# A change to a kernel

A Trainium2 kernel in raw Bass. Each change is traced through the code before it is run; then its result is given, and at the end why.

## The kernel

This version passes the check below. Parts that the changes do not touch are left out, as marked.

~~~python
from contextlib import ExitStack
import concourse.bass as bass
from concourse import mybir
F32 = mybir.dt.float32
U8 = mybir.dt.uint8
BF16 = mybir.dt.bfloat16
F16 = mybir.dt.float16
I32 = mybir.dt.int32
U32 = mybir.dt.uint32
ALU = mybir.AluOpType
ACT = mybir.ActivationFunctionType
P = 128
# ... lines 13 to 15 left out
TOP_K_EXPERTS = 8
MASKED = -1e35
FLOOR = -1e30
REMOVED = -3e38
N_BANKS = 8
BANK = 512
SLOTS = 96
# ... lines 23 to 32 stand in the diff
    C = ctx_in.shape[2]
    NT = B * S // P
    HB = S // P
    NE0, _, GU = gate_up.shape
    I0 = GU // 2
    KC = D // P
    IC = I0 // P
    T = B * S
    NE, I1, _ = w_down.shape
    HALF = T // 2
    TE = HALF // NE0
    TOPK = max(1, int(S * TOP_K_RATIO))
    ROUNDS = -(-TOPK // 8)
    SIM_SCALE = 1.0 / (float(C // HEADS0) ** 0.5 * HEADS0)
    SCORE_SCALE = float(C) ** -0.5
# ... lines 48 to 60 stand in the diff
        def sem(name):
            return stack.enter_context(nc.semaphore(name))
        ident = sb("ident", [P, P])
        xs = sb("xs", [P, NT, D])
        ctx_rows = sb("ctx_rows", [P, NT, C])
        ctx_t = sb("ctx_t", [C, T])
# ... lines 67 to 69 left out
        proj_rows = sb("proj_t", [P, 4, T])
        proj_t = proj_rows[0:C]
        sim = sb("sim", [P, NT, S])
        work = sb("work", [P, NT, S])
        top8 = sb("top8", [P, NT, ROUNDS, 8])
        adj = sb("adj", [P, NT, S])
# ... lines 76 to 95 left out
        base = sb("base", [P, NT, D])
        xn = sb("xn", [P, NT, D])
        xn_t = sb("xn_t", [P, KC, T])
# ... lines 99 to 110 left out
        router = sb("router", [P, KC, NE])
        logits = sb("logits", [P, NT, NE])
        logits_left = sb("logits_left", [P, NT, NE])
        l_top = sb("l_top", [P, NT, TOP_K_EXPERTS])
        l_neg = sb("l_neg", [P, NT])
# ... lines 116 to 137 stand in the diff
        over_end = sb("over_end", [P, NE])
        list_scratch = sb("list_scratch", [P, 3, NE])
        row_id = sb("row_id", [P, 1])
        slot_row = sb("slot_row", [P, SUBS])
        expert_id = sb("expert_id", [P, NE])
        over_of = sb("over_of", [P, 4])
# ... lines 144 to 169 stand in the diff
        bank_filled = sem("bank_filled")
        evac = {who: sem(who + "_evac") for who in ("act", "dve")}
        tanh_ready = sem("tanh_ready")
        coef_ready = sem("coef_ready")
        dve_step = sem("dve_step")
        pen_step, pen_ready = sem("pen_step"), sem("pen_ready")
        sig_ready, adj_ready = sem("sig_ready"), sem("adj_ready")
        base_ready = sem("base_ready")
        var_ready, rstd_ready, shift_ready = sem("var_ready"), sem("rstd_ready"), sem("shift_ready")
        top8_ready, rest_ready = sem("top8_ready"), sem("rest_ready")
        ab_ready = sem("ab_ready")
        xn_ready = sem("xn_ready")
        h0_ready = sem("h0_ready")
        ebias_ready, exp_ready, dead_ready = sem("ebias_ready"), sem("exp_ready"), sem("dead_ready")
        l_neg_ready, e_ready, rw_ready = sem("l_neg_ready"), sem("e_ready"), sem("rw_ready")
        consts_ready, rows_ready, rows_cleared = sem("consts_ready"), sem("rows_ready"), sem("rows_cleared")
        x3_ready, x_rows_ready = sem("x3_ready"), sem("x_rows_ready")
        chosen_ready, place_ready, over_diag_ready, over_ready = sem("chosen_ready"), sem("place_ready"), sem("over_diag_ready"), sem("over_ready")
        placed = [sem(f"placed{b}") for b in range(B)]
        x_landed = [sem(f"x_landed{n}") for n in range(X_RING)]
        w_landed = [sem(f"w_landed{n}") for n in range(W_RING)]
        scattered = [sem(f"scattered{n}") for n in range(Y_RING)]
        xt_filled, xt_copied, gu_filled = sem("xt_filled"), sem("xt_copied"), sem("gu_filled")
# ... lines 193 to 200 stand in the diff
            fills.append((name, engine))
            return len(fills) - 1
        F_CTX, F_PROJ, F_SIM, F_SCORE = {}, {}, {}, {}
# ... lines 204 to 206 left out
        F_SIM[0], F_SIM[1] = add_fill("sim", "dve"), add_fill("sim", "act")
        F_CTX[1] = add_fill("ctx", "act")
        F_PROJ[0, 1], F_PROJ[1, 1] = add_fill("q0", "act"), add_fill("k0", "act")
        F_SIM[2], F_SIM[3] = add_fill("sim", "act"), add_fill("sim", "act")
# ... lines 211 to 253 left out
        F_OVER = add_fill("over", "dve")
# ... lines 255 to 258 left out
        def bank(i):
            return psum[:, i % N_BANKS, :]
# ... lines 261 to 263 left out
        def tiles_of(b):
            return range(0, NT) if b is None else range(b * HB, (b + 1) * HB)
# ... lines 266 to 274 left out
        def need(eng, semaphore, n):
            if not (isinstance(n, int) and n <= 0):
                eng.wait_ge(semaphore, n)
# ... lines 278 to 282 left out
        SCATTERED = [16 * SUBS * len(range(n, UNITS, Y_RING)) for n in range(Y_RING)]
        block = stack.enter_context(nc.Block())
        @block.sync
        def _(sp):
# ... lines 287 to 292 left out
            sp.dma_start(gates[:, 0:2], g_xattn.rearrange("(a n) -> a n", a=1).to_broadcast([P, 2])).then_inc(ld["gates"], 16)
            sp.dma_start(gates[:, 2:4], g_ffn.rearrange("(a n) -> a n", a=1).to_broadcast([P, 2])).then_inc(ld["gates"], 16)
            sp.dma_start(gates[:, 4:5], gamma_raw.to_broadcast([P, 1])).then_inc(ld["gates"], 16)
            sp.dma_start(mask_s8[:], mask_ss.rearrange("(h p) m -> p h m", p=P)).then_inc(ld["ms"], 16)
            sp.dma_start(mask_b8[:].rearrange("p b s -> p (b s)"), mask_bs.rearrange("(a b) s -> a (b s)", a=1).to_broadcast([P, B * S])).then_inc(ld["mb"], 16)
            for e in range(NE0):
                sp.dma_start(gu_w[:, e], gate_up[e].rearrange("(k p) n -> p k n", p=P)).then_inc(ld["gu"], 16)
# ... lines 300 to 309 stand in the diff
                sp.dma_start(wgu[:, n].rearrange("p k n -> p (k n)"), w_gate_up[(e + 1) % NE]).then_inc(w_landed[n], 16)
                sp.dma_start(wd[:, n], w_down[(e + 1) % NE]).then_inc(w_landed[n], 16)
            def load_rows(e):
                n = e % X_RING
                need(sp, xt_copied, e - X_RING + 1)
                sp.dma_start(x_slots[n][0:SLOTS].rearrange("p i d -> p (i d)"),
                             by_expert[e + 1, 0:CAP * ROW].rearrange("(p n) -> p n", p=SLOTS)).then_inc(x_landed[n], 16)
            emptied(sp, F_SCORE[B - 1])
            for e in range(W_RING):
                load_weights(e)
            total_over = load_over(sp)
            for b in range(B):
                sp.wait_ge(placed[b], 16 * HB * TOP_K_EXPERTS)
            for e in range(X_RING):
                load_rows(e)
            for e in range(UNITS):
                if e + W_RING <= UNITS:
                    load_weights(e + W_RING)
                if e + X_RING < UNITS:
                    load_rows(e + X_RING)
            with sp.Fori(0, total_over) as j:
                first = sp.value_load(over_first[0:1, bass.ds(j, 1)], min_val=0, max_val=NE * T)
                e = load_over_expert(sp, j + 1)
                sp.wait_ge(xt_copied, j + UNITS)
                sp.dma_start(x_slots[LAST_X][0:SLOTS].rearrange("p i d -> p (i d)"),
                             rows_dram[bass.ds(first, CAP)].rearrange("(p i) d -> p (i d)", p=SLOTS)).then_inc(over_x, 16)
                sp.wait_ge(y_filled, j + (UNITS + 1))
# ... lines 337 to 350 stand in the diff
            sp.wait_ge(stored, 16 * NT)
            sp.wait_ge(w_landed[LAST_W], total_over * 32 + LAST_W_LANDED)
            sp.sem_inc(over_begun, 1)
        @block.gpsimd
        def _(pool):
            pool.memset(ident[:], 0.0).then_inc(ident_zero, 1)
            pool.wait_ge(ident_zero, 1)
# ... lines 358 to 364 stand in the diff
            pool.memset(ones_f[:], 1.0).then_inc(consts_ready, 1)
            pool.iota(row_id[:], [[0, 1]], base=0, channel_multiplier=1, allow_small_or_imprecise_dtypes=True).then_inc(consts_ready, 1)
# ... lines 367 to 374 stand in the diff
            pool.tensor_scalar(pen_s[:], mask_s8[:], MASKED, None, ALU.mult).then_inc(pen_step, 1)
            pool.wait_ge(ld["mb"], 16)
            pool.tensor_scalar(pen_b[:], mask_b8[:], MASKED, None, ALU.mult).then_inc(pen_step, 1)
            pool.wait_ge(pen_step, 3)
            for b in range(B):
                for h in range(HB):
                    pool.tensor_tensor(pen[:, b * HB + h], pen_s[:, h], pen_b[:, b], ALU.add).then_inc(pen_ready, 1)
            def inverse_deviation(n, b):
                tiles, count = span(b), layernorm_count(n, b)
                pool.wait_ge(var_ready, count)
                pool.tensor_tensor(rstd[:, n, tiles], var_eps[:, n, tiles], minus_half[:, tiles], ALU.pow).then_inc(rstd_ready, 1)
                pool.wait_ge(rstd_ready, count)
                pool.tensor_tensor(shift[:, n, tiles], neg_mean[:, n, tiles], rstd[:, n, tiles], ALU.mult).then_inc(shift_ready, 1)
            def up_times_silu(half, experts):
                for e in experts:
# ... lines 390 to 393 left out
                    pool.tensor_tensor(h0_t[:, q % 2].rearrange("p i t -> p (i t)"), silu0[:, q % 2], up0[:, q % 2],
                                       ALU.mult).then_inc(h0_ready, 1)
# ... lines 396 to 398 left out
            pool.tensor_scalar(a_scale[:], rstd[:, 0], coef[:, 2:3], 1.0, ALU.mult, ALU.add).then_inc(ab_ready, 1)
            pool.tensor_scalar(a_shift[:], shift[:, 0], coef[:, 2:3], None, ALU.mult).then_inc(ab_ready, 1)
# ... lines 401 to 410 left out
            def place_rows(b, picked_from, picked_to):
                for n in range(picked_from, picked_to):
                    h, k = n // TOP_K_EXPERTS, n % TOP_K_EXPERTS
                    t = b * HB + h
# ... lines 415 to 420 stand in the diff
            PICKS = HB * TOP_K_EXPERTS
            place_rows(0, 0, 2)
            inverse_deviation(2, 2)
# ... lines 424 to 427 left out
            place_rows(0, 10, 13)
            inverse_deviation(3, 3)
            place_rows(0, 13, PICKS)
# ... lines 431 to 442 stand in the diff
                pool.wait_ge(y_ready, j + (UNITS + 1))
# ... lines 444 to 451 stand in the diff
                if i >= N_BANKS:
                    emptied(pe, i - N_BANKS)
            pe.wait_ge(ident_ready, 1)
            def transpose_ctx(half):
                begin(F_CTX[half])
                for t in range(NT // 2):
                    last = pe.transpose(bank(F_CTX[half])[0:C, t * P:(t + 1) * P], ctx_rows[:, half * (NT // 2) + t, :], ident[:])
                last.then_inc(bank_filled, 1)
            def project(w, half):
                i = F_PROJ[w, half]
                begin(i)
                pe.matmul(bank(i)[0:C, :], w_t[:, w, :], ctx_t[:, half * HALF:(half + 1) * HALF], start=True, stop=True).then_inc(bank_filled, 1)
# ... lines 464 to 496 left out
            def transpose_adj(b):
                i = F_ADJT[b]
                begin(i)
                pe.wait_ge(adj_ready, HB * (b + 1))
# ... lines 501 to 505 left out
            def transpose_normed(fill, rows, ready, b):
                i = fill[b]
                begin(i)
                pe.wait_ge(ready, HB * (b + 1))
# ... lines 510 to 523 left out
            def expert_gate_up0(q):
                half, e = q // NE0, q % NE0
# ... lines 526 to 585 left out
            def rank_rows(b):
# ... lines 587 to 589 left out
                for h in range(HB):
                    t = b * HB + h
                    at = bank(i)[:, h * NE:(h + 1) * NE]
                    for n in range(t):
# ... lines 594 to 600 stand in the diff
            transpose_y0(3)
            transpose_normed(F_XNT2, x_rows, x_rows_ready, 2)
            router_logits(2)
            transpose_normed(F_XNT2, x_rows, x_rows_ready, 3)
# ... lines 605 to 608 left out
            for t in range(NT):
                last = pe.matmul(bank(F_COUNT)[:, 0:NE], ones_b[:], chosen[:, t, :], start=t == 0, stop=t == NT - 1)
# ... lines 611 to 613 left out
            pe.matmul(bank(F_OVER)[:, 0:3 * P], ones_f[:], over_diag[:].rearrange("p n j -> p (n j)"), start=True, stop=True).then_inc(bank_filled, 1)
            emptied(pe, F_OVER)
            emptied(pe, F_LOGIT[B - 1])
            total_over = load_over(pe)
            def transpose_slots(e):
                n = e % X_RING
                pe.wait_ge(x_landed[n], 16 * (e // X_RING + 1))
# ... lines 621 to 653 left out
            with pe.Fori(0, total_over) as j:
                pe.wait_ge(over_x, j * 16 + 16)
                pe.wait_ge(xt_copied, j + UNITS)
                pe.sem_inc(over_begun, 1)
# ... lines 658 to 665 left out
                pe.sem_inc(over_begun, 1)
                for part in range(2):
                    for k in range(KC):
                        last = pe.matmul(psum[0:I1, 2 + LAST_TWO, part * CAP:(part + 1) * CAP], wgu[:, LAST_W, k, part * I1:(part + 1) * I1],
                                         x_slots_t[:, LAST_TWO, k, :], start=k == 0, stop=k == KC - 1)
                last.then_inc(gu_filled, 1)
                pe.wait_ge(h_ready, j + (UNITS + 1))
                pe.wait_ge(y_ready, j + UNITS)
                pe.sem_inc(over_begun, 1)
                for i in range(SUBS):
                    last = pe.matmul(psum[0:SLOTS, 4 + LAST_TWO, i * D:(i + 1) * D], h1_t[:, LAST_TWO, i * SLOTS:(i + 1) * SLOTS], wd[:, LAST_W, :],
                                     start=True, stop=True)
# ... lines 678 to 690 stand in the diff
                act.wait_ge(bank_filled, i + 1)
            def copy_ctx(half):
                filled(F_CTX[half])
                act.copy(ctx_t[:, half * HALF:(half + 1) * HALF], bank(F_CTX[half])[0:C, :]).then_inc(evac["act"], 1)
            def copy_projection(w, half):
                i = F_PROJ[w, half]
                filled(i)
                dst = proj_t[:, w, half * HALF:(half + 1) * HALF]
                if w < 2:
                    act.copy(dst, bank(i)[0:C, :]).then_inc(evac["act"], 1)
                else:
                    act.activation(dst, bank(i)[0:C, :], ACT.Identity, bias=bias1[:, w - 2:w - 1]).then_inc(evac["act"], 1)
            def copy_scaled(dst, fill, b, scale):
                filled(fill[b])
                act.mul(dst[:, span(b)].rearrange("p h s -> p (h s)"), bank(fill[b]), scale).then_inc(evac["act"], 1)
# ... lines 706 to 716 left out
            for b in range(B):
                emptied(act, F_SIM[b])
                act.activation(adj[:, span(b)], sim[:, span(b)], ACT.Sigmoid).then_inc(sig_ready, 1)
# ... lines 720 to 726 left out
            for t in range(NT):
                act.activation(base[:, t], xs[:, t], ACT.Identity, bias=a_shift[:, t:t + 1], scale=a_scale[:, t:t + 1]).then_inc(base_ready, 1)
            def normalise(n, b):
                act.wait_ge(shift_ready, layernorm_count(n, b))
                for t in tiles_of(b):
                    dst, ready = (x_rows[:, t, 0:D], x_rows_ready) if n == 3 else (xn[:, t], xn_ready)
                    act.activation(dst, xs[:, t], ACT.Identity, bias=shift[:, n, t:t + 1], scale=rstd[:, n, t:t + 1]).then_inc(ready, 1)
# ... lines 734 to 738 left out
            def evacuate_down(q):
                filled(F_DOWN[q])
                half, e = q // NE0, q % NE0
# ... lines 742 to 745 left out
            def silu_and_up0(q):
# ... lines 747 to 749 left out
                act.activation(silu0[:, q % 2], bank(F_GATE[q])[:, 0:IC * TE], ACT.Silu).then_inc(evac["act"], 1)
                filled(F_UP[q])
                act.copy(up0[:, q % 2], bank(F_UP[q])[:, 0:IC * TE]).then_inc(evac["act"], 1)
            def exp_scores(b):
                for t in tiles_of(b):
                    act.wait_ge(ebias_ready, t + 1)
                    act.activation(work[:, t], work[:, t], ACT.Exp, bias=exp_bias[:, t:t + 1], scale=rstd[:, 2, t:t + 1],
                                   accum_out=row_sum[:, t:t + 1]).then_inc(exp_ready, 1)
            def copy_logits(b):
                filled(F_LOGIT[b])
                act.copy(logits[:, span(b)].rearrange("p h n -> p (h n)"), bank(F_LOGIT[b])[:, 0:HB * NE]).then_inc(evac["act"], 1)
            def exp_logits(b):
                act.wait_ge(l_neg_ready, b + 1)
                for t in tiles_of(b):
                    act.activation(e_val[:, t], logits[:, t], ACT.Exp, bias=l_neg[:, t:t + 1]).then_inc(e_ready, 1)
# ... lines 765 to 783 left out
            act.preload_act_table(ACT.Silu)
# ... lines 785 to 788 left out
            silu_and_up0(NE0 + 2)
            evacuate_down(NE0 + 1)
            normalise(3, 1)
            evacuate_xnt(F_XNT2, False, 0)
            evacuate_xnt(F_XNT2, False, 1)
            silu_and_up0(2 * NE0 - 1)
            copy_logits(0)
            copy_logits(1)
            evacuate_down(2 * NE0 - 2)
            evacuate_down(2 * NE0 - 1)
            act.preload_act_table(ACT.Exp)
            exp_logits(0)
            exp_logits(1)
            exp_scores(2)
            exp_scores(3)
            finish_x3(0)
            finish_x3(1)
            normalise(3, 2)
            evacuate_xnt(F_XNT2, False, 2)
# ... lines 808 to 811 left out
            exp_logits(2)
            copy_logits(3)
            exp_logits(3)
            finish_x3(3)
            act.preload_act_table(ACT.Silu)
            total_over = load_over(act)
            def silu_gate(e):
                act.wait_ge(gu_filled, e + 1)
                need(act, h_ready, e - 1)
                act.activation(silu1[:, e % 2], psum[0:I1, 2 + e % 2, 0:CAP], ACT.Silu).then_inc(silu1_ready, 1)
            def copy_y(e):
# ... lines 823 to 829 stand in the diff
                    copy_y(e - 1)
            copy_y(UNITS - 1)
            with act.Fori(0, total_over) as j:
                act.wait_ge(gu_filled, j + (UNITS + 1))
                act.wait_ge(h_ready, j + UNITS)
# ... lines 835 to 841 stand in the diff
            def link(ins):
                steps[0] += 1
                ins.then_inc(dve_step, 1)
                dve.wait_ge(dve_step, steps[0])
            def filled(i):
                dve.wait_ge(bank_filled, i + 1)
            def statistics(n, b):
                tiles, both = tiles_of(b), span(b)
                for t in tiles:
                    last = dve.bn_stats(stats[:, t], xs[:, t])
                link(last)
# ... lines 853 to 856 left out
                dve.tensor_scalar(var_eps[:, n, both], mv[:, n, both, 1], EPS, None, ALU.add).then_inc(var_ready, 1)
            filled(F_W)
            dve.tensor_copy(w_t[:].rearrange("p w c -> p (w c)"), bank(F_W)[0:C, 0:4 * C]).then_inc(evac["dve"], 1)
            filled(F_PROJ[1, 0])
            dve.tensor_copy(proj_t[:, 1, 0:HALF], bank(F_PROJ[1, 0])[0:C, :]).then_inc(evac["dve"], 1)
            filled(F_SIM[0])
            dve.tensor_scalar(sim[:, 0:HB, :].rearrange("p h s -> p (h s)"), bank(F_SIM[0]), SIM_SCALE, None,
                              ALU.mult).then_inc(evac["dve"], 1)
            def keep_top(b):
                emptied(dve, F_SIM[b])
                tiles = range(b * HB, (b + 1) * HB)
                for r in range(ROUNDS):
                    for t in tiles:
                        if r:
                            dve.wait_ge(rest_ready, t % HB + 1 + HB * ((ROUNDS - 1) * b + r - 1))
                        dve.max(top8[:, t, r], (work if r else sim)[:, t]).then_inc(top8_ready, 1)
                    if r < ROUNDS - 1:
                        for t in tiles:
                            dve.wait_ge(top8_ready, t % HB + 1 + HB * (ROUNDS * b + r))
                            dve.match_replace(work[:, t], top8[:, t, r], (work if r else sim)[:, t], REMOVED).then_inc(rest_ready, 1)
                dve.wait_ge(top8_ready, HB * ROUNDS * (b + 1))
                dve.wait_ge(sig_ready, b + 1)
                for t in tiles:
                    kth = top8[:, t, (TOPK - 1) // 8, (TOPK - 1) % 8:(TOPK - 1) % 8 + 1]
                    dve.scalar_tensor_tensor(out=adj[:, t], in0=sim[:, t], scalar=kth, in1=adj[:, t], op0=ALU.is_ge,
                                             op1=ALU.mult).then_inc(adj_ready, 1)
# ... lines 883 to 889 left out
            def mix_adjacencies(b):
                two = span(b)
                filled(F_ADJT[b])
                dve.tensor_tensor(adj[:, two].rearrange("p h s -> p (h s)"), adj[:, two].rearrange("p h s -> p (h s)"),
                                  bank(F_ADJT[b]), ALU.add).then_inc(evac["dve"], 1)
                emptied(dve, F_ADJT[b])
                dve.wait_ge(base_ready, HB * (b + 1))
                link(dve.scalar_tensor_tensor(out=xs[:, two], in0=adj[:, two], scalar=coef[:, 1:2], in1=base[:, two],
                                              op0=ALU.mult, op1=ALU.add))
            def add_layer0(b):
                filled(F_YT[b])
                dve.scalar_tensor_tensor(out=xs[:, span(b)].rearrange("p h s -> p (h s)"), in0=bank(F_YT[b]),
                                         scalar=tg[:, 2:3], in1=xs[:, span(b)].rearrange("p h s -> p (h s)"),
                                         op0=ALU.mult, op1=ALU.add).then_inc(evac["dve"], 1)
                emptied(dve, F_YT[b])
            def masked_scores(b):
                tiles = tiles_of(b)
# ... lines 907 to 915 left out
                for t in tiles:
                    dve.scalar_tensor_tensor(out=exp_bias[:, t:t + 1], in0=row_max[:, t:t + 1], scalar=-1.0,
                                             in1=rstd[:, 2, t:t + 1], op0=ALU.mult, op1=ALU.mult).then_inc(ebias_ready, 1)
            def add_softmax(b):
                tiles, both = tiles_of(b), span(b)
# ... lines 921 to 923 left out
                dve.wait_ge(exp_ready, tiles.stop)
# ... lines 925 to 931 left out
                dve.sem_inc(dead_ready, 1)
            def choose_experts(b):
                tiles, both = tiles_of(b), span(b)
                emptied(dve, F_LOGIT[b])
                for t in tiles:
                    last = dve.max(l_top[:, t], logits[:, t])
                link(last)
                dve.tensor_scalar(l_neg[:, both], l_top[:, both, 0], -1.0, None, ALU.mult).then_inc(l_neg_ready, 1)
                for t in tiles:
                    last = dve.match_replace(logits_left[:, t], l_top[:, t], logits[:, t], REMOVED)
                link(last)
                dve.tensor_scalar(chosen[:, both], logits_left[:, both], REMOVED / 2, None, ALU.is_lt).then_inc(chosen_ready, 1)
# ... lines 944 to 955 stand in the diff
                emptied(dve, F_RANK[b])
                link(dve.tensor_tensor(place[:, both], place[:, both], chosen[:, both], ALU.mult))
                for t in tiles:
                    last = dve.max(place8[:, t], place[:, t])
                link(last)
                dve.tensor_scalar(place_at[:, both], place8[:, both], -1.0, None, ALU.add).then_inc(place_ready, 1)
            def router_weights(b):
                tiles, both = tiles_of(b), span(b)
                dve.wait_ge(e_ready, tiles.stop)
                dve.wait_ge(chosen_ready, b + 1)
                for t in tiles:
                    last = dve.scalar_tensor_tensor(out=e_val[:, t], in0=chosen[:, t], scalar=1.0, in1=e_val[:, t], op0=ALU.mult,
                                                    op1=ALU.mult, accum_out=e_sum[:, t:t + 1])
# ... lines 969 to 983 stand in the diff
                statistics(1, b)
            keep_top(2)
            mix_adjacencies(2)
# ... lines 987 to 994 left out
            emptied(dve, F_SCORE[B - 1])
            masked_scores(0)
            masked_scores(1)
            for b in (0, 1):
                add_softmax(b)
# ... lines 1000 to 1006 stand in the diff
                statistics(2, b)
            masked_scores(2)
            masked_scores(3)
            for b in (2, 3):
# ... lines 1011 to 1020 stand in the diff
            dve.tensor_scalar(n_over[:], bank(F_COUNT)[:, 0:NE], 1.0, -1.0, ALU.max, ALU.add).then_inc(evac["dve"], 1)
            emptied(dve, F_COUNT)
            link(dve.tensor_scalar(n_over_i[:, 0], n_over[:], 683.0, None, ALU.mult))
            link(dve.tensor_scalar(n_over_i[:, 1], n_over_i[:, 0], 17, None, ALU.arith_shift_right))
            link(dve.tensor_copy(n_over[:], n_over_i[:, 1]))
            link(dve.tensor_scalar(n_over[:, 0:1], n_over[:, 0:1], 1.0, None, ALU.add))
            link(dve.tensor_tensor_scan(over_end[:], n_over[:], zeros[:], 0.0, ALU.add, ALU.add))
            dve.tensor_copy(over_total[0:1, 0:1], over_end[0:1, NE - 1:NE])
            link(dve.tensor_scalar(list_scratch[:, 0], over_end[:], row_id[:], 0.0, ALU.is_le, ALU.add, accum_out=over_of[:, 0:1]))
            link(dve.scalar_tensor_tensor(out=list_scratch[:, 1], in0=over_end[:], scalar=row_id[:], in1=n_over[:],
                                          op0=ALU.is_le, op1=ALU.mult, accum_out=over_of[:, 1:2]))
            link(dve.tensor_scalar(over_of[:, 0:1], over_of[:, 0:1], float(NE - 1), None, ALU.min))
            link(dve.tensor_tensor(over_of[:, 1:2], row_id[:], over_of[:, 1:2], ALU.subtract))
            link(dve.tensor_scalar(over_of[:, 3:4], over_of[:, 0:1], 0.0, None, ALU.is_gt))
            link(dve.tensor_tensor(over_of[:, 1:2], over_of[:, 1:2], over_of[:, 3:4], ALU.add))
            link(dve.tensor_scalar(over_of[:, 1:2], over_of[:, 1:2], float(CAP), None, ALU.mult))
            link(dve.scalar_tensor_tensor(out=list_scratch[:, 2], in0=expert_id[:], scalar=over_of[:, 0:1], in1=counts[:],
                                          op0=ALU.is_equal, op1=ALU.mult, accum_out=over_of[:, 2:3]))
            link(dve.tensor_tensor(over_of[:, 2:3], over_of[:, 2:3], over_of[:, 1:2], ALU.subtract))
            link(dve.scalar_tensor_tensor(out=over_of[:, 1:2], in0=over_of[:, 0:1], scalar=float(T), in1=over_of[:, 1:2], op0=ALU.mult, op1=ALU.add))
            for n in range(3):
                last = dve.tensor_scalar(over_diag[:, n], ident[:], over_of[:, n:n + 1], None, ALU.mult)
            last.then_inc(over_diag_ready, 1)
            filled(F_OVER)
# ... lines 1045 to 1074 stand in the diff
                up_times_silu1(e)
                if e + 2 < UNITS:
                    copy_slots_t(e + 2)
            with dve.Fori(0, total_over) as j:
# ... lines 1079 to 1100 stand in the diff
def kernel(**inputs):
    import numpy as _np
    import concourse.bacc as _bacc
# ... lines 1104 to 1125 left out
~~~

## The check

Each version is built for the chip and then run in the instruction-level simulator with its race detector on. The run must end, and the outputs must be finite and agree with the reference within bounds. A version can fail by a data race, a semaphore race, a deadlock, NaN or inf, wrong values, a read of memory that it has not written, or a refusal by the build. The simulator fills memory that was never written with NaN and refuses most reads of bytes that still belong to an earlier tile. The race detector takes semaphore waits and drains, with what follows from them, as order. Queue order serves between TensorE's matmuls and transposes, except in the row-tile case below; on another engine it does not order a compute instruction's write after an earlier compute instruction's read, whatever the distance. It also counts as data races, when nothing orders them, two engines on one PSUM bank and 32-partition quadrant, reads included; two matmuls from different row tiles of one tiling mode into one bank and quadrant; and two Pool instructions in which different Q7 cores both read or both write the same 16 partitions, the cores being counted from each operand's start partition. A wait on an engine's compute instruction covers its earlier compute instructions. Most reads of SBUF or PSUM bytes last written under another tensor's name are refused, padding included.

## Change 1, to the kernel above

~~~diff
--- before.py
+++ after.py
@@ -23,10 +23,9 @@
 SUBS = 2
 CAP = SLOTS * SUBS
 W_RING = 8
-X_RING = 10
+X_RING = 9
 Y_RING = 4
 T_RING = 8
-K_RING = 4
 def gated_layers_kernel(nc, x, ctx_in, mask_ss, mask_bs, g_xattn, g_ffn, wq0, wk0, gamma_raw, gate_up, down,
                         wq1, bq1, wk1, bk1, router_w, w_gate_up, w_down, out):
     B, S, D = x.shape
@@ -48,13 +47,14 @@
     x_f = x.rearrange("b s d -> (b s) d").rearrange("(t p) d -> p t d", p=P)
     out_f = out.rearrange("b s d -> (b s) d").rearrange("(t p) d -> p t d", p=P)
     ctx_f = ctx_in.rearrange("b s d -> (b s) d").rearrange("(t p) d -> p t d", p=P)
-    ROW = D + NE
+    ROW = D + 1 + NE
     UNITS = NE - 1
     LAST_W_LANDED = 32 * (UNITS // W_RING + 1)
     LAST_W, LAST_X, LAST_Y, LAST_T, LAST_TWO = UNITS % W_RING, UNITS % X_RING, UNITS % Y_RING, UNITS % T_RING, UNITS % 2
     MAX_OVER = P // 2
+    CLEAR_P = P // 2
     rows_dram = nc.dram_tensor("expert_rows", [NE * T + CAP, ROW], F32, kind="Internal").ap()
-    picks_dram = nc.dram_tensor("token_picks", [T * TOP_K_EXPERTS, D], F32, kind="Internal").ap()
+    sums_dram = [nc.dram_tensor(f"token_sums{n}", [T + CAP, D], F32, kind="Internal").ap() for n in range(Y_RING)]
     with ExitStack() as stack:
         def sb(name, shape, dt=F32):
             return stack.enter_context(nc.sbuf_tensor(name, shape, dt))
@@ -116,22 +116,17 @@
         e_val = sb("e_val", [P, NT, NE])
         e_sum = sb("e_sum", [P, NT])
         e_scale = sb("e_scale", [P, NT])
-        rw = sb("rw", [P, NT, NE])
         zeros = sb("zeros", [P, NE])
         chosen = sb("chosen", [P, NT, NE], BF16)
         before = sb("before", [P, P], BF16)
         ones_b = sb("ones_b", [P, P], BF16)
         ones_f = sb("ones_f", [P, P])
-        order = sb("order", [P, NT, NE])
-        token_end = sb("token_end", [P, NT])
         first_row = sb("first_row", [P, NE])
         place = sb("place", [P, NT, NE])
         place8 = sb("place8", [P, NT, TOP_K_EXPERTS])
         place_at = sb("place_at", [P, NT, TOP_K_EXPERTS], U32)
         x_rows = sb("x_rows", [P, NT, ROW])
         empty_rows = sb("empty_rows", [P, SUBS, ROW])
-        pick_w = sb("pick_w", [P, NT, TOP_K_EXPERTS])
-        picked = xn[:].rearrange("p t d -> p (t d)").rearrange("p (t k n) -> p t k n", t=4, k=TOP_K_EXPERTS)
         counts = sb("counts", [P, NE])
         n_over = sb("n_over", [P, NE])
         n_over_i = sb("n_over_i", [P, 2, NE], I32)
@@ -144,26 +139,28 @@
         over_diag = sb("over_diag", [P, 3, P])
         over_void = sb("over_void", [P, SUBS, P])
         over_target = sb("over_target", [P, SUBS], U32)
+        over_w = sb("over_w", [P, SUBS])
+        spare_row = sb("spare_row", [P, SUBS])
         over_expert = sb("over_expert", [1, P], I32)
         over_first = sb("over_first", [1, P], I32)
         over_total = sb("over_total", [1, 4], I32)
         reuse = gu_w[:].rearrange("p e k n -> p (e k n)")
-        cuts = [0, 4 * SUBS * ROW]
+        cuts = [0, 3 * SUBS * ROW]
         for n in (2 * KC * CAP, 2 * CAP, 2 * CAP):
             cuts.append(cuts[-1] + n)
-        x_homes = [(reuse, n) for n in range(4)]
+        x_homes = [(reuse, n) for n in range(3)]
         for home in (sim, work):
             x_homes += [(home[:].rearrange("p t s -> p (t s)"), n) for n in range(3)]
         x_slots = [home[:, n * SUBS * ROW:(n + 1) * SUBS * ROW].rearrange("p (i d) -> p i d", i=SUBS) for home, n in x_homes]
         target = sb("target", [P, T_RING, SUBS], U32)
+        slot_w = sb("slot_w", [P, T_RING, SUBS])
         x_slots_t = reuse[:, cuts[1]:cuts[2]].rearrange("p (n k c) -> p n k c", n=2, k=KC)
         silu1 = reuse[0:I1, cuts[2]:cuts[3]].rearrange("p (n c) -> p n c", n=2)
         h1_t = reuse[0:I1, cuts[3]:cuts[4]].rearrange("p (n c) -> p n c", n=2)
         wgu = sb("wgu", [P, W_RING, KC, 2 * I1])
         wd = proj_rows[0:I1].rearrange("p w t -> p (w t)")[:, 0:W_RING * D].rearrange("p (n d) -> p n d", n=W_RING)
         y_slots = down_w[:].rearrange("p e i d -> p (e i d)").rearrange("p (n i d) -> p n i d", n=Y_RING, i=SUBS)
-        diag = xn_t[:].rearrange("p k t -> p (k t)").rearrange("p (n k j) -> p n k j", n=2, k=TOP_K_EXPERTS)
-        picks = [t[:].rearrange("p t s -> p (t s)") for t in (sim, work, adj, base)]
+        sums = [t[:].rearrange("p t s -> p (t s)").rearrange("p (t d) -> p t d", d=D) for t in (sim, work, adj, base)]
         psum = stack.enter_context(nc.psum_tensor("psum", [P, N_BANKS, BANK], F32))
         ld = {n: sem("ld_" + n) for n in ("x", "ctx", "w", "bias", "gates", "ms", "mb", "gu", "down", "router")}
         ident_zero, ident_ready = sem("ident_zero"), sem("ident_ready")
@@ -193,8 +190,9 @@
         silu1_ready, h_ready, y_filled, y_ready = sem("silu1_ready"), sem("h_ready"), sem("y_filled"), sem("y_ready")
         over_x, over_target_ready = sem("over_x"), sem("over_target_ready")
         over_begun = sem("over_begun")
-        picks_landed = [sem(f"picks_landed{n}") for n in range(K_RING)]
-        diag_ready, picks_summed = sem("diag_ready"), sem("picks_summed")
+        sums_cleared = sem("sums_cleared")
+        sums_landed = [sem(f"sums_landed{n}") for n in range(Y_RING)]
+        tokens_summed = sem("tokens_summed")
         out_ready, stored = sem("out_ready"), sem("stored")
         fills = []
         def add_fill(name, engine):
@@ -300,10 +298,13 @@
             for e in range(NE0):
                 sp.dma_start(down_w[:, e], down[e].rearrange("(k p) n -> p k n", p=P)).then_inc(ld["down"], 16)
             sp.dma_start(router[:], router_w.rearrange("(k p) n -> p k n", p=P)).then_inc(ld["router"], 16)
-            sp.wait_ge(rows_ready, 2)
+            sp.wait_ge(rows_ready, 3)
             by_expert = rows_dram[0:NE * T].rearrange("(e r) d -> e (r d)", e=NE)
             sp.dma_start(by_expert[:, 0:CAP * ROW].rearrange("e (p n) -> p e n", p=SLOTS),
                          empty_rows[0:SLOTS].rearrange("p (a i) d -> p a (i d)", a=1).to_broadcast([SLOTS, NE, SUBS * ROW])).then_inc(rows_cleared, 16)
+            for n in range(Y_RING):
+                sp.dma_start(sums_dram[n].rearrange("(r p) d -> p r d", p=CLEAR_P),
+                             empty_rows[0:CLEAR_P, 0:1, 0:D].to_broadcast([CLEAR_P, (T + CAP) // CLEAR_P, D])).then_inc(sums_cleared, 16)
             def load_weights(e):
                 n = e % W_RING
                 need(sp, y_filled, e - W_RING + 1)
@@ -337,14 +338,14 @@
                 sp.dma_start(wgu[:, LAST_W].rearrange("p k n -> p (k n)"), w_gate_up[bass.ds(e, 1)].rearrange("a p n -> p (a n)")).then_inc(w_landed[LAST_W], 16)
                 sp.dma_start(wd[:, LAST_W], w_down[bass.ds(e, 1)].rearrange("a p n -> p (a n)")).then_inc(w_landed[LAST_W], 16)
             for n in range(Y_RING):
-                if n != LAST_Y:
+                if n == LAST_Y:
+                    sp.wait_ge(scattered[n], total_over * (16 * SUBS) + SCATTERED[n])
+                    sp.sem_inc(over_begun, 1)
+                else:
                     sp.wait_ge(scattered[n], SCATTERED[n])
-            sp.wait_ge(scattered[LAST_Y], total_over * (16 * SUBS) + SCATTERED[LAST_Y])
-            sp.sem_inc(over_begun, 1)
-            picks_f = picks_dram.rearrange("(t p k) d -> t p (k d)", p=P, k=TOP_K_EXPERTS)
-            for t in range(NT):
-                need(sp, picks_summed, t - K_RING + 1)
-                sp.dma_start(picks[t % K_RING], picks_f[t]).then_inc(picks_landed[t % K_RING], 16)
+                for half in range(2):
+                    tiles = slice(half * NT // 2, (half + 1) * NT // 2)
+                    sp.dma_start(sums[n][:, tiles], sums_dram[n][0:T].rearrange("(t p) d -> p t d", p=P)[:, tiles]).then_inc(sums_landed[n], 16)
             for t in range(NT):
                 sp.wait_ge(out_ready, t + 1)
                 sp.dma_start(out_f[:, t], xs[:, t]).then_inc(stored, 16)
@@ -358,7 +359,8 @@
             pool.affine_select(out=ident[:], in_=ident[:], compare_op=ALU.not_equal, fill=1.0, base=0,
                                pattern=[[-1, P]], channel_multiplier=1).then_inc(ident_ready, 1)
             pool.memset(empty_rows[:, :, 0:D], 0.0).then_inc(rows_ready, 1)
-            pool.memset(empty_rows[:, :, D:ROW], 1.0).then_inc(rows_ready, 1)
+            pool.memset(empty_rows[:, :, D + 1:ROW], 0.0).then_inc(rows_ready, 1)
+            pool.iota(empty_rows[:, :, D].bitcast(U32), [[1, SUBS]], base=T, channel_multiplier=SUBS).then_inc(rows_ready, 1)
             pool.memset(minus_half[:], -0.5).then_inc(pen_step, 1)
             pool.memset(zeros[:], 0.0).then_inc(consts_ready, 1)
             pool.memset(ones_b[:], 1.0).then_inc(consts_ready, 1)
@@ -367,8 +369,9 @@
             pool.iota(slot_row[:], [[1, SUBS]], base=0, channel_multiplier=SUBS, allow_small_or_imprecise_dtypes=True).then_inc(consts_ready, 1)
             pool.iota(expert_id[:], [[1, NE]], base=0, channel_multiplier=0, allow_small_or_imprecise_dtypes=True).then_inc(consts_ready, 1)
             pool.iota(first_row[:], [[T, NE]], base=1, channel_multiplier=0, allow_small_or_imprecise_dtypes=True).then_inc(consts_ready, 1)
-            pool.iota(token_end[:], [[P * TOP_K_EXPERTS, NT]], base=TOP_K_EXPERTS, channel_multiplier=TOP_K_EXPERTS, allow_small_or_imprecise_dtypes=True).then_inc(consts_ready, 1)
-            pool.wait_ge(consts_ready, 8)
+            pool.iota(spare_row[:], [[1, SUBS]], base=T, channel_multiplier=SUBS, allow_small_or_imprecise_dtypes=True).then_inc(consts_ready, 1)
+            pool.iota(x_rows[:, :, D].bitcast(U32), [[P, NT]], base=0, channel_multiplier=1).then_inc(consts_ready, 1)
+            pool.wait_ge(consts_ready, 9)
             pool.affine_select(out=before[:], in_=ones_b[:], compare_op=ALU.is_gt, fill=0.0, base=0,
                                pattern=[[1, P]], channel_multiplier=-1).then_inc(consts_ready, 1)
             pool.wait_ge(ld["ms"], 16)
@@ -415,6 +418,7 @@
                     if n == 0:
                         pool.wait_ge(rows_cleared, 16)
                         pool.wait_ge(place_ready, b + 1)
+                        pool.wait_ge(rw_ready, b + 1)
                         pool.wait_ge(x_rows_ready, HB * (b + 1))
                     pool.indirect_dma_start(rows_dram, bass.IndirectOffsetOnAxis(ap=place_at[:, t, k:k + 1], axis=0),
                                             x_rows[:, t, :], None).then_inc(placed[b], 16)
@@ -431,12 +435,13 @@
             for b in range(1, B):
                 place_rows(b, 0, PICKS)
             total_over = load_over(pool)
+            pool.wait_ge(sums_cleared, 16 * Y_RING)
             def scatter(e):
                 n = e % Y_RING
                 pool.wait_ge(y_ready, e + 1)
                 for i in range(SUBS):
-                    pool.indirect_dma_start(picks_dram, bass.IndirectOffsetOnAxis(ap=target[0:SLOTS, e % T_RING, i:i + 1], axis=0),
-                                            y_slots[0:SLOTS, n, i, :], None, bounds_check=T * TOP_K_EXPERTS - 1, oob_is_err=False).then_inc(scattered[n], 16)
+                    pool.indirect_dma_start(sums_dram[n], bass.IndirectOffsetOnAxis(ap=target[0:SLOTS, e % T_RING, i:i + 1], axis=0),
+                                            y_slots[0:SLOTS, n, i, :], None, bounds_check=T + CAP - 1, oob_is_err=True, compute_op=ALU.add).then_inc(scattered[n], 16)
             for e in range(UNITS):
                 scatter(e)
             with pool.Fori(0, total_over) as j:
@@ -444,8 +449,8 @@
                 pool.wait_ge(over_target_ready, j + 1)
                 pool.sem_inc(over_begun, 1)
                 for i in range(SUBS):
-                    pool.indirect_dma_start(picks_dram, bass.IndirectOffsetOnAxis(ap=over_target[0:SLOTS, i:i + 1], axis=0),
-                                            y_slots[0:SLOTS, LAST_Y, i, :], None, bounds_check=T * TOP_K_EXPERTS - 1, oob_is_err=False).then_inc(scattered[LAST_Y], 16)
+                    pool.indirect_dma_start(sums_dram[LAST_Y], bass.IndirectOffsetOnAxis(ap=over_target[0:SLOTS, i:i + 1], axis=0),
+                                            y_slots[0:SLOTS, LAST_Y, i, :], None, bounds_check=T + CAP - 1, oob_is_err=True, compute_op=ALU.add).then_inc(scattered[LAST_Y], 16)
         @block.tensor
         def _(pe):
             def begin(i):
@@ -594,7 +599,7 @@
                         pe.matmul(at, ones_b[:], chosen[:, n, :], start=n == 0, stop=False)
                     last = pe.matmul(at, before[:], chosen[:, t, :], start=t == 0, stop=True)
                 last.then_inc(bank_filled, 1)
-            pe.wait_ge(consts_ready, 9)
+            pe.wait_ge(consts_ready, 10)
             rank_rows(0)
             rank_rows(1)
             transpose_y0(2)
@@ -678,13 +683,13 @@
                 last.then_inc(y_filled, 1)
             pe.wait_ge(y_ready, total_over + UNITS)
             pe.sem_inc(over_begun, 1)
-            for t in range(NT):
-                pe.wait_ge(diag_ready, t + 1)
-                pe.wait_ge(picks_landed[t % K_RING], 16 * (t // K_RING + 1))
-                for k in range(TOP_K_EXPERTS):
-                    last = pe.matmul(psum[:, t, 0:D], diag[:, t % 2, k, :], picks[t % K_RING][:, k * D:(k + 1) * D],
-                                     start=k == 0, stop=k == TOP_K_EXPERTS - 1)
-                last.then_inc(picks_summed, 1)
+            for half in range(2):
+                for n in range(Y_RING):
+                    pe.wait_ge(sums_landed[n], 16 * (half + 1))
+                for t in range(half * NT // 2, (half + 1) * NT // 2):
+                    for n in range(Y_RING):
+                        last = pe.matmul(psum[:, t, 0:D], ident[:], sums[n][:, t], start=n == 0, stop=n == Y_RING - 1)
+                    last.then_inc(tokens_summed, 1)
         @block.scalar
         def _(act):
             def filled(i):
@@ -823,7 +828,10 @@
                 n = e % Y_RING
                 act.wait_ge(y_filled, e + 1)
                 need(act, scattered[n], 16 * SUBS * (e // Y_RING))
-                act.copy(y_slots[0:SLOTS, n].rearrange("p i d -> p (i d)"), psum[0:SLOTS, 4 + e % 2, 0:SUBS * D]).then_inc(y_ready, 1)
+                for i in range(SUBS):
+                    last = act.activation(y_slots[0:SLOTS, n, i], psum[0:SLOTS, 4 + e % 2, i * D:(i + 1) * D], ACT.Copy,
+                                          scale=slot_w[0:SLOTS, e % T_RING, i:i + 1])
+                last.then_inc(y_ready, 1)
             for e in range(UNITS):
                 silu_gate(e)
                 if e:
@@ -835,7 +843,10 @@
                 act.activation(silu1[:, LAST_TWO], psum[0:I1, 2 + LAST_TWO, 0:CAP], ACT.Silu).then_inc(silu1_ready, 1)
                 act.wait_ge(y_filled, j + (UNITS + 1))
                 act.wait_ge(scattered[LAST_Y], j * (16 * SUBS) + SCATTERED[LAST_Y])
-                act.copy(y_slots[0:SLOTS, LAST_Y].rearrange("p i d -> p (i d)"), psum[0:SLOTS, 4 + LAST_TWO, 0:SUBS * D]).then_inc(y_ready, 1)
+                for i in range(SUBS):
+                    last = act.activation(y_slots[0:SLOTS, LAST_Y, i], psum[0:SLOTS, 4 + LAST_TWO, i * D:(i + 1) * D], ACT.Copy,
+                                          scale=over_w[0:SLOTS, i:i + 1])
+                last.then_inc(y_ready, 1)
         @block.vector
         def _(dve):
             steps = [0]
@@ -944,12 +955,7 @@
             def place_rows(b):
                 tiles, both = tiles_of(b), span(b)
                 dve.wait_ge(chosen_ready, b + 1)
-                dve.wait_ge(consts_ready, 9)
-                for t in tiles:
-                    last = dve.tensor_tensor_scan(order[:, t], chosen[:, t], zeros[:], 0.0, ALU.add, ALU.add)
-                link(last)
-                for t in tiles:
-                    dve.tensor_scalar(x_rows[:, t, D:ROW].bitcast(U32), order[:, t], -1.0, token_end[:, t:t + 1], ALU.mult, ALU.add)
+                dve.wait_ge(consts_ready, 10)
                 filled(F_RANK[b])
                 dve.tensor_tensor(place[:, both], bank(F_RANK[b])[:, 0:HB * NE].rearrange("p (h e) -> p h e", h=HB),
                                   first_row[:].rearrange("p (a e) -> p a e", a=1).to_broadcast([P, HB, NE]), ALU.add).then_inc(evac["dve"], 1)
@@ -969,15 +975,8 @@
                 link(last)
                 link(dve.reciprocal(e_scale[:, both], e_sum[:, both]))
                 link(dve.tensor_scalar(e_scale[:, both], e_scale[:, both], tg[:, 3:4], None, ALU.mult))
-                dve.tensor_tensor(rw[:, both], e_val[:, both], e_scale[:, both].rearrange("p (t a) -> p t a", a=1).to_broadcast([P, HB, NE]),
+                dve.tensor_tensor(x_rows[:, both, D + 1:ROW], e_val[:, both], e_scale[:, both].rearrange("p (t a) -> p t a", a=1).to_broadcast([P, HB, NE]),
                                   ALU.mult).then_inc(rw_ready, 1)
-            def pick_weights(b):
-                dve.wait_ge(rw_ready, b + 1)
-                for t in tiles_of(b):
-                    for k in range(TOP_K_EXPERTS):
-                        last = dve.scalar_tensor_tensor(out=picked[:, t % 4, k], in0=order[:, t], scalar=float(TOP_K_EXPERTS - k), in1=rw[:, t],
-                                                        op0=ALU.is_equal, op1=ALU.mult, accum_out=pick_w[:, t, k:k + 1])
-                link(last)
             keep_top(1)
             for b in (0, 1):
                 mix_adjacencies(b)
@@ -1000,7 +999,9 @@
                 statistics(3, b)
             choose_experts(0)
             choose_experts(1)
+            router_weights(0)
             place_rows(0)
+            router_weights(1)
             place_rows(1)
             for b in (2, 3):
                 add_layer0(b)
@@ -1011,10 +1012,10 @@
                 add_softmax(b)
                 statistics(3, b)
             choose_experts(2)
-            router_weights(0)
+            choose_experts(3)
+            router_weights(2)
             place_rows(2)
-            choose_experts(3)
-            router_weights(1)
+            router_weights(3)
             place_rows(3)
             filled(F_COUNT)
             dve.tensor_copy(counts[:], bank(F_COUNT)[:, 0:NE])
@@ -1045,30 +1046,22 @@
             dve.tensor_copy(over_expert[:], bank(F_OVER)[0:1, 0:P])
             dve.tensor_copy(over_first[:], bank(F_OVER)[0:1, P:2 * P])
             for i in range(SUBS):
-                last = dve.tensor_scalar(over_void[:, i], bank(F_OVER)[:, 2 * P:3 * P], slot_row[:, i:i + 1], float(1 << 20), ALU.is_le, ALU.mult)
+                last = dve.tensor_scalar(over_void[:, i], bank(F_OVER)[:, 2 * P:3 * P], slot_row[:, i:i + 1], spare_row[:, i:i + 1], ALU.is_le, ALU.mult)
             last.then_inc(evac["dve"], 1)
             emptied(dve, F_OVER)
             dve.sem_inc(over_ready, 1)
-            router_weights(2)
-            router_weights(3)
-            for b in range(B):
-                pick_weights(b)
             total_over = load_over(dve)
             def copy_slots_t(e):
                 dve.wait_ge(xt_filled, e + 1)
                 need(dve, gu_filled, e - 1)
                 need(dve, scattered[e % Y_RING], 16 * SUBS * ((e - T_RING) // Y_RING + 1))
-                dve.tensor_copy(target[0:SLOTS, e % T_RING], x_slots[e % X_RING][0:SLOTS, :, D + e + 1].bitcast(U32))
+                dve.tensor_copy(target[0:SLOTS, e % T_RING], x_slots[e % X_RING][0:SLOTS, :, D].bitcast(U32))
+                dve.tensor_copy(slot_w[0:SLOTS, e % T_RING], x_slots[e % X_RING][0:SLOTS, :, D + e + 2])
                 dve.tensor_copy(x_slots_t[:, e % 2].rearrange("p k n -> p (k n)"), psum[:, e % 2, 0:KC * CAP]).then_inc(xt_copied, 1)
             def up_times_silu1(e):
                 dve.wait_ge(silu1_ready, e + 1)
                 need(dve, y_filled, e - 1)
                 dve.tensor_tensor(h1_t[:, e % 2], silu1[:, e % 2], psum[0:I1, 2 + e % 2, CAP:2 * CAP], ALU.mult).then_inc(h_ready, 1)
-            def build_diag(t):
-                need(dve, picks_summed, t - 1)
-                for k in range(TOP_K_EXPERTS):
-                    last = dve.tensor_scalar(diag[:, t % 2, k, :], ident[:], pick_w[:, t, k:k + 1], None, ALU.mult)
-                last.then_inc(diag_ready, 1)
             copy_slots_t(0)
             copy_slots_t(1)
             for e in range(UNITS):
@@ -1079,22 +1072,22 @@
                 e = load_over_expert(dve, j)
                 dve.wait_ge(over_x, j * 16 + 16)
                 dve.wait_ge(scattered[LAST_Y], j * (16 * SUBS) + SCATTERED[LAST_Y])
-                dve.tensor_tensor(over_target[0:SLOTS], x_slots[LAST_X][0:SLOTS, :, bass.ds(e + D, 1)].rearrange("p i a -> p (i a)").bitcast(U32),
-                                  over_void[0:SLOTS, :, bass.ds(j, 1)].rearrange("p i a -> p (i a)"), ALU.max).then_inc(over_target_ready, 1)
+                dve.tensor_copy(over_w[0:SLOTS], x_slots[LAST_X][0:SLOTS, :, bass.ds(e + D + 1, 1)].rearrange("p i a -> p (i a)"))
+                for i in range(SUBS):
+                    last = dve.scalar_tensor_tensor(out=over_target[0:SLOTS, i:i + 1], in0=x_slots[LAST_X][0:SLOTS, i, D:D + 1].bitcast(U32),
+                                                    scalar=spare_row[0:SLOTS, i:i + 1], in1=over_void[0:SLOTS, i, bass.ds(j, 1)],
+                                                    op0=ALU.min, op1=ALU.max)
+                last.then_inc(over_target_ready, 1)
                 dve.wait_ge(xt_filled, j + (UNITS + 1))
                 dve.wait_ge(gu_filled, j + UNITS)
                 dve.tensor_copy(x_slots_t[:, LAST_TWO].rearrange("p k n -> p (k n)"), psum[:, LAST_TWO, 0:KC * CAP]).then_inc(xt_copied, 1)
                 dve.wait_ge(silu1_ready, j + (UNITS + 1))
                 dve.wait_ge(y_filled, j + UNITS)
                 dve.tensor_tensor(h1_t[:, LAST_TWO], silu1[:, LAST_TWO], psum[0:I1, 2 + LAST_TWO, CAP:2 * CAP], ALU.mult).then_inc(h_ready, 1)
-            build_diag(0)
-            build_diag(1)
             dve.wait_ge(x3_ready, NT)
             for t in range(NT):
-                dve.wait_ge(picks_summed, t + 1)
+                dve.wait_ge(tokens_summed, t + 1)
                 dve.tensor_tensor(xs[:, t], psum[:, t, 0:D], x3[:, t], ALU.add).then_inc(out_ready, 1)
-                if t + 2 < NT:
-                    build_diag(t + 2)
 _INS = ["x", "ctx_512", "mask_SxS2_bk1", "mask_BxS2_bf0", "g_xattn", "g_ffn", "L0_xattn_Wq", "L0_xattn_Wk",
         "L0_xattn_gamma_raw", "L0_ffn_gate_up_proj", "L0_ffn_down_proj", "L1_xattn_Wq", "L1_xattn_bq", "L1_xattn_Wk",
         "L1_xattn_bk", "L1_ffn_gate_w"]
~~~

### Trace

1. The hunks in order.
- `X_RING` goes from 10 to 9 and `K_RING` is removed.
- `ROW = D + 1 + NE`; `CLEAR_P = 64`; four DRAM tensors `sums_dram[n]` of shape `[T + CAP, D]` replace `picks_dram`.
- `rw`, `order`, `token_end`, `pick_w` and `picked` are removed.
- New tensors `over_w`, `spare_row`, `slot_w`; three `x_homes` in `reuse`; `sums` views on `sim, work, adj, base`.
- New semaphores `sums_cleared`, `sums_landed`, `tokens_summed`.
- SP: `rows_ready` wait of 3, and four clearing DMAs.
- SP tail: two loads per `sums[n]`, both on `sums_landed[n]`.
- Pool: `empty_rows` gets three writes.
- Pool: two new iotas, `consts_ready` wait of 9.
- Pool `place_rows` also waits on `rw_ready`.
- Pool `scatter` and the overflow scatter become `compute_op=ALU.add` into `sums_dram`.
- PE: `consts_ready` wait of 10; the final sum uses `ident` matmuls.
- ACT: `copy_y` and the overflow copy become scaled activations.
- DVE: the `order` scan goes, the weights go into `x_rows`, and the calls are reordered.
- DVE: `over_void` uses `spare_row`; `slot_w`, `over_w` and `over_target` are written; `build_diag` goes.

2. Shapes. `HALF` fills a 512-column bank, so T = 1024, NT = 8, B = 4, HB = 2, S = 256. The old `picks` view of `sim` held 8·256 = 2048 = 8·D, so D = 256 and `sums[n]` is `[128, 8, 256]`. CAP = 192 and (1024+192)/64 = 19 exactly. NE is not printed. With NE = 64, ROW = 321 and three slots take 3·2·321 = 1926 ≤ 2048 floats of `sim`. `x_homes` has 3+3+3 = 9 entries, equal to `X_RING`. `reuse` shrinks from 4·2·320 = 2560 to 1926. The layout fits.

3. Constant counts. `rows_ready` gets memset, memset, iota, which is 3, and SP waits for 3. `consts_ready` gets `zeros`, `ones_b`, `ones_f`, `row_id`, `slot_row`, `expert_id`, `first_row`, `spare_row`, `x_rows` iota, which is 9. `before` makes 10, the value PE and DVE wait for. Columns 0:D, D and D+1:ROW of `empty_rows` are disjoint and cover the row. `sums_cleared` reaches 4·16 = 64, and Pool waits for `16 * Y_RING`.

4. Who writes `x_rows` before the Pool scatter reads it? ACT writes 0:D (`x_rows_ready`), the Pool iota writes column D (before Pool's own wait for 9), and DVE writes D+1:ROW (`rw_ready`, now awaited at `n == 0`). Every column has a writer and a wait.

5. Can the reorder block? `router_weights(0)` waits `e_ready` ≥ 2 from `exp_logits(0)`, which waits `l_neg_ready` from `choose_experts(0)`, already issued. Before it ACT runs `evacuate_down(2 * NE0 - 1)`, which depends on PE and Pool order. Pool now stops at `place_rows(0, 0, 2)` until `rw_ready` ≥ 1. Pool lines 401 to 410 and 424 to 427 and the PE order around `rank_rows` are left out, so a cycle through `up_times_silu` or an `evacuate_down` cannot be traced. For batch 2, `choose_experts(3)` needs `copy_logits(3)`, which follows `exp_logits(2)`, which needs only `choose_experts(2)`. Pool has finished `inverse_deviation(3, 3)` before `place_rows(1, ...)`. The printed lines form no cycle.

6. Accumulating scatters. Unit e issues, after the single wait `pool.wait_ge(y_ready, e + 1)`, two DMAs, i = 0 and i = 1, both adding into `sums_dram[e % 4]`. Do they touch the same row? Slot (p, i) of one expert holds one token, since a token picks an expert once, or an empty row with index T + 2p + i. Within a unit the 192 indices are distinct. Across units, e = 0 and e = 4 share `sums_dram[0]`. `copy_y(4)` waits `scattered[0]` ≥ 32 before `y_ready` reaches 5, which Pool awaits, and 32 is the full count at that point. The last unit has the same chain. The Trainium skill, in "DMA: Bandwidth & Descriptors", says an accumulating DMA beside another access of the same bytes loses data. The bytes here are disjoint within a unit and ordered across units. If the detector takes the whole tensor as the footprint, the old pair of scatters into `picks_dram` also had no wait between them. How an indirect footprint is computed, the Trainium skill does not say.

7. `slot_w`. DVE writes slot `e % 8` in `copy_slots_t(e)` before the instruction that increments `xt_copied`. ACT reads it after `y_filled` ≥ e+1, which follows through PE's gate-up on `xt_copied`. The overwrite at e = 8 waits `scattered[0]` ≥ 32·(0+1), after `y_ready` ≥ 1, so ACT's read for unit 0 is done. Column `D + e + 2` is the weight of expert e+1, which matches `by_expert[e + 1]`; e = 62 gives column 320, the last of 321.

8. Overflow loop. `over_w` is written after `scattered[LAST_Y]` ≥ 32j + `SCATTERED`, which follows ACT's read in trip j−1. ACT's read in trip j follows `y_filled`, which depends on DVE's later `h_ready`. For void slots `over_void` = spare, min(id, spare) ≤ spare, so the target is T + 2p + i ≤ 1215, inside the bounds check. Valid slots give the token id, below 1024. The operand mix of a U32 `in0` with F32 scalars has no printed build check.

9. The final loads. For each n SP issues, with no wait between them:
`sp.dma_start(sums[n][:, tiles], ...).then_inc(sums_landed[n], 16)` for half 0, then for half 1.
PE waits `pe.wait_ge(sums_landed[n], 16 * (half + 1))`, so 16 for half 0 and 32 for half 1. Is 16 reached only by the half-0 load? Both loads are in flight on one semaphore. The Trainium skill, in "DMA: Bandwidth & Descriptors", states that HWDGE completion is not FIFO per issuing engine, and that with two DMAs on one semaphore the later one's early engine increments can fill the count. The old loop had `need(sp, picks_summed, t - K_RING + 1)`, which held the second load on a `picks_landed` semaphore until the first was consumed. That wait left with the block and nothing replaces it. The wait for 16 can be met by either load or by a mixture, for all four n, on every run. The wait for 32 is the full count and is sound.

10. Destinations of those loads. `sums[0]` and `sums[1]` overlay `x_slots` in `sim` and `work`. With UNITS = 63, `LAST_X` = 0 lies in `reuse`. The loop's `sp.wait_ge(y_filled, j + (UNITS + 1))` covers the last unit's slot reads, and expert 0 always adds one trip. The `over_begun` increment is still issued once by SP at that point. The final PSUM writes follow `y_ready` ≥ `total_over + UNITS`, unchanged.

11. Weighing. Steps 3, 4, 7, 8 and 10 close. A build refusal, a deadlock through unprinted lines (step 5) and a data race report on the accumulating scatters (step 6) would come earlier, but none is shown by the printed lines. The fault of step 9 is structural and independent of data: `sums_landed[n] >= 16` is a wait that two unordered increments can meet. The forecast is a semaphore race at PE's first-half wait, with a data race on `sums[n]` as the form it could also be reported in.

Verdict before the run: it fails with a semaphore race (chance of passing: 10 in 100).

### Result

The version failed with a semaphore race.

~~~text
SemaphoreRace: PE (I-2778) waits for semaphore $182 sums_landed0 >= 16, which can be met by SP (I-453) (incremented it to 16) and also by SP (I-454) (incremented it to 32): on hardware the wait may pass after either.
~~~

## Trying a fix

Step 9 of the trace found this fault. PE's (I-2778) is the half-0 wait on `sums_landed0`; SP's (I-453) and (I-454) are the two loads of `sums[0]`. The same slip stands for n = 1 to 3. Each half needs a semaphore that the other never increments.

~~~diff
--- before.py
+++ after.py
@@ -192,5 +192,5 @@
         over_begun = sem("over_begun")
         sums_cleared = sem("sums_cleared")
-        sums_landed = [sem(f"sums_landed{n}") for n in range(Y_RING)]
+        sums_landed = [sem(f"sums_landed{half}") for half in range(2)]
         tokens_summed = sem("tokens_summed")
         out_ready, stored = sem("out_ready"), sem("stored")
@@ -346,5 +346,5 @@
                 for half in range(2):
                     tiles = slice(half * NT // 2, (half + 1) * NT // 2)
-                    sp.dma_start(sums[n][:, tiles], sums_dram[n][0:T].rearrange("(t p) d -> p t d", p=P)[:, tiles]).then_inc(sums_landed[n], 16)
+                    sp.dma_start(sums[n][:, tiles], sums_dram[n][0:T].rearrange("(t p) d -> p t d", p=P)[:, tiles]).then_inc(sums_landed[half], 16)
             for t in range(NT):
                 sp.wait_ge(out_ready, t + 1)
@@ -685,6 +685,5 @@
             pe.sem_inc(over_begun, 1)
             for half in range(2):
-                for n in range(Y_RING):
-                    pe.wait_ge(sums_landed[n], 16 * (half + 1))
+                pe.wait_ge(sums_landed[half], 16 * Y_RING)
                 for t in range(half * NT // 2, (half + 1) * NT // 2):
                     for n in range(Y_RING):
~~~

Each half now has one semaphore, raised by its four loads to exactly 4·16 = 64, and PE waits for 64. No proper subset of the loads meets that wait, and the other half cannot add to it. The semaphore count falls from four to two. The first run reached this late wait, so what remains is the final sum, the stores and wrong values from the weights or the accumulating scatters. Chance of passing: 88 in 100.

The patched version passed the check.

The run confirms that nothing else stopped the check once both halves had their own counts; the patched version was not run on a chip. The patch cures the fault: each half's semaphore is met only by its four complete loads. It gives up nothing, since PE already waited for all four `n` before each half's matmuls, and half 1's loads may still be in flight during half 0. No other printed place needs mending.

## Why change 1 failed

The rule comes from the Trainium skill, "DMA: Bandwidth & Descriptors": HWDGE completion is not FIFO per issuing engine, so a count below the total of the DMAs in flight on one semaphore names none of them. Before the change, `need(sp, picks_summed, t - K_RING + 1)` held each reuse of a `picks_landed` semaphore. A chip would be harmed too: PE could sum half 0 of `sums[n]` while part of it still holds old bytes of `sim`, `work`, `adj` or `base` (not run).

The trace in hindsight. Step 9 decided it. One phrase of step 2 is wrong as worded: `reuse` is a view of `gu_w` and keeps its size, and what shrinks from 2560 to 1926 is the part taken by the x slots, `cuts[1]`.

Steps 2, 7 and 10 assumed NE = 64 (ROW = 321, column 320, `LAST_X` = 0). NE is not printed, but the removed `picked` view gives it: the 8·256 = 2048 floats of `xn` split as 4·8·n, so n = 64, and `picked[:, t % 4, k]` was written from `order[:, t]`, which is NE wide. Step 5 rested on left-out Pool and PE lines, and step 7 on PE's left-out wait on `xt_copied` before the gate-up matmuls. No wait on `over_begun` is printed, so step 10 could check only its increment.

The first run reached PE's half-0 wait on `sums_landed0`, so the build accepted step 8's U32 and F32 operands and step 5's reorder did not deadlock in it. The patched version keeps the reorder and the paired accumulating scatters and passes, so the checker accepts step 6's pattern.

To carry over. When a change splits a load into several DMAs that increment one semaphore, check every wait below the total count. Such a wait is sound only if each increment that it does not count is ordered after the wait, or after the increments that it counts. Where neither order holds, give each DMA, or each group that is awaited in full, a semaphore of its own.
